# A change to a kernel

A Trainium2 kernel in Tile for eight cores. Each change is traced through the code before it is run; then its result is given, and at the end why.

## The reference

~~~python
import numpy as np
import jax
import jax.numpy as jnp
def _softmax(x, axis=-1):
    return jax.nn.softmax(x, axis=axis)
def _gelu(x):
    return jax.nn.gelu(x, approximate=True)
def _silu(x):
    return jax.nn.silu(x)
def _sigmoid(x):
    return jax.nn.sigmoid(x)
def _layernorm(x, axis=-1, eps=1e-05):
    m = jnp.mean(x, axis=axis, keepdims=True)
    v = jnp.var(x, axis=axis, keepdims=True)
    return (x - m) / jnp.sqrt(v + eps)
def _scatter_add(tgt, idx, src, axis=0):
    return tgt.at[idx].add(src)
def _segment_sum(src, seg, n):
    return jax.ops.segment_sum(src, seg, n)
kernel_name = 'mk_seq_preln_d1_jaxref_r8_8ba3ef'
def setup_float32(seed: int=0):
    np.random.seed(seed)
    _w = jnp.asarray
    def _L0_attn_setup():
        import jax, jax.numpy as jnp
        import numpy as np
        B, S, IN_DIM, D_MODEL, NUM_HEADS = (4, 256, 128, 128, 16)
        HEAD_DIM = D_MODEL // NUM_HEADS
        CAUSAL = True
        NEG = -9000000000000000.0
        def _xavier(key, shape):
            fan_out, fan_in = shape
            limit = (6.0 / (fan_in + fan_out)) ** 0.5
            return jax.random.uniform(key, shape, jnp.float32, -limit, limit)
        key = jax.random.key(0)
        ks = jax.random.split(key, 5)
        x = jax.random.normal(ks[0], (B, S, IN_DIM), jnp.float32)
        Wq = _xavier(ks[1], (D_MODEL, IN_DIM))
        Wk = _xavier(ks[2], (D_MODEL, IN_DIM))
        Wv = _xavier(ks[3], (D_MODEL, IN_DIM))
        Wo = _xavier(ks[4], (D_MODEL, D_MODEL))
        bq = jnp.zeros((D_MODEL,), jnp.float32)
        bk = jnp.zeros((D_MODEL,), jnp.float32)
        bv = jnp.zeros((D_MODEL,), jnp.float32)
        bo = jnp.zeros((D_MODEL,), jnp.float32)
        return {'x': x, 'Wq': Wq, 'bq': bq, 'Wk': Wk, 'bk': bk, 'Wv': Wv, 'bv': bv, 'Wo': Wo, 'bo': bo}
    _L0_attn_in = _L0_attn_setup()
    def _L0_ffn_setup():
        import jax, jax.numpy as jnp
        import numpy as np
        D_MODEL, FF_DIM = (128, 256)
        N_SHARED, N_ROUTED, TOP_K = (1, 8, 2)
        BATCH, SEQ = (2, 256)
        key = jax.random.key(0)
        ks = jax.random.split(key, 8)
        init = lambda k, shape: jax.random.normal(k, shape, jnp.float32) * 0.02
        x = jax.random.normal(ks[0], (BATCH, SEQ, D_MODEL), jnp.float32)
        Wg = init(ks[1], (D_MODEL, N_ROUTED))
        Ws1 = init(ks[2], (D_MODEL, FF_DIM))
        Ws3 = init(ks[3], (D_MODEL, FF_DIM))
        Ws2 = init(ks[4], (FF_DIM, D_MODEL))
        We1 = init(ks[5], (N_ROUTED, D_MODEL, FF_DIM))
        We3 = init(ks[6], (N_ROUTED, D_MODEL, FF_DIM))
        We2 = init(ks[7], (N_ROUTED, FF_DIM, D_MODEL))
        return {'x': x, 'Wg': Wg, 'Ws1': Ws1, 'Ws3': Ws3, 'Ws2': Ws2, 'We1': We1, 'We3': We3, 'We2': We2}
    _L0_ffn_in = _L0_ffn_setup()
    _d = {'L0_attn_x': _L0_attn_in['x'], 'L0_attn_Wq': _L0_attn_in['Wq'], 'L0_attn_bq': _L0_attn_in['bq'], 'L0_attn_Wk': _L0_attn_in['Wk'], 'L0_attn_bk': _L0_attn_in['bk'], 'L0_attn_Wv': _L0_attn_in['Wv'], 'L0_attn_bv': _L0_attn_in['bv'], 'L0_attn_Wo': _L0_attn_in['Wo'], 'L0_attn_bo': _L0_attn_in['bo'], 'L0_ffn_Wg': _L0_ffn_in['Wg'], 'L0_ffn_Ws1': _L0_ffn_in['Ws1'], 'L0_ffn_Ws3': _L0_ffn_in['Ws3'], 'L0_ffn_Ws2': _L0_ffn_in['Ws2'], 'L0_ffn_We1': _L0_ffn_in['We1'], 'L0_ffn_We3': _L0_ffn_in['We3'], 'L0_ffn_We2': _L0_ffn_in['We2']}
    _x0 = _d['L0_attn_x']
    _d['L0_attn_x'] = jax.random.normal(jax.random.fold_in(jax.random.key(0), 1), (4, 1024, 128), dtype=_x0.dtype)
    del _x0
    return _d
def reference_float32(L0_attn_x, L0_attn_Wq, L0_attn_bq, L0_attn_Wk, L0_attn_bk, L0_attn_Wv, L0_attn_bv, L0_attn_Wo, L0_attn_bo, L0_ffn_Wg, L0_ffn_Ws1, L0_ffn_Ws3, L0_ffn_Ws2, L0_ffn_We1, L0_ffn_We3, L0_ffn_We2):
    def _L0_attn_ref(x, Wq, bq, Wk, bk, Wv, bv, Wo, bo):
        import jax, jax.numpy as jnp
        import numpy as np
        B, S, IN_DIM, D_MODEL, NUM_HEADS = (4, 256, 128, 128, 16)
        HEAD_DIM = D_MODEL // NUM_HEADS
        CAUSAL = True
        NEG = -9000000000000000.0
        def _xavier(key, shape):
            fan_out, fan_in = shape
            limit = (6.0 / (fan_in + fan_out)) ** 0.5
            return jax.random.uniform(key, shape, jnp.float32, -limit, limit)
        batch, seq, _ = x.shape
        q = x @ Wq.T + bq
        k = x @ Wk.T + bk
        v = x @ Wv.T + bv
        def split(t):
            return t.reshape(batch, seq, NUM_HEADS, HEAD_DIM).transpose(0, 2, 1, 3)
        q, k, v = (split(q), split(k), split(v))
        scores = jnp.einsum('bhqd,bhkd->bhqk', q, k) / jnp.sqrt(jnp.float32(HEAD_DIM))
        if CAUSAL:
            mask = jnp.tril(jnp.ones((seq, seq), bool))
            scores = jnp.where(mask, scores, jnp.float32(NEG))
        attn = jax.nn.softmax(scores, axis=-1)
        out = jnp.einsum('bhqk,bhkd->bhqd', attn, v)
        out = out.transpose(0, 2, 1, 3).reshape(batch, seq, D_MODEL)
        return out @ Wo.T + bo
    def _L0_ffn_ref(x, Wg, Ws1, Ws3, Ws2, We1, We3, We2):
        import jax, jax.numpy as jnp
        import numpy as np
        D_MODEL, FF_DIM = (128, 256)
        N_SHARED, N_ROUTED, TOP_K = (1, 8, 2)
        BATCH, SEQ = (2, 256)
        B, S, d = x.shape
        E = Wg.shape[1]
        xf = x.reshape(-1, d)
        T = xf.shape[0]
        gates = jax.nn.sigmoid(xf @ Wg)
        vals, idx = jax.lax.top_k(gates, TOP_K)
        vals = vals / vals.sum(axis=-1, keepdims=True)
        w = jnp.zeros((T, E), x.dtype).at[jnp.arange(T)[:, None], idx].add(vals)
        shared = jax.nn.silu(xf @ Ws1) * (xf @ Ws3) @ Ws2
        h = jax.nn.silu(jnp.einsum('td,edf->tef', xf, We1)) * jnp.einsum('td,edf->tef', xf, We3)
        routed = jnp.einsum('tef,efd,te->td', h, We2, w)
        out = (shared + routed) / (N_SHARED + TOP_K)
        return out.reshape(B, S, d)
    x = L0_attn_x
    x = x + _L0_attn_ref(_layernorm(x, axis=-1), L0_attn_Wq, L0_attn_bq, L0_attn_Wk, L0_attn_bk, L0_attn_Wv, L0_attn_bv, L0_attn_Wo, L0_attn_bo)
    x = x + _L0_ffn_ref(_layernorm(x, axis=-1), L0_ffn_Wg, L0_ffn_Ws1, L0_ffn_Ws3, L0_ffn_Ws2, L0_ffn_We1, L0_ffn_We3, L0_ffn_We2)
    return x
_drawn_inputs = setup_float32
def setup_float32(seed=0):
    import zlib
    import numpy as np
    out = dict(_drawn_inputs(seed))
    spreads = {'L0_attn_bq': (0.0, 0.664),
     'L0_attn_bk': (0.0, 0.8),
     'L0_attn_bv': (0.0, 0.1),
     'L0_attn_bo': (0.0, 0.1)}
    factors = {'L0_ffn_Wg': 8.0,
     'L0_ffn_Ws1': 8.0,
     'L0_ffn_Ws3': 8.0,
     'L0_ffn_Ws2': 8.0,
     'L0_ffn_We1': 8.0,
     'L0_ffn_We3': 8.0,
     'L0_ffn_We2': 8.0}
    for name, (base, spread) in spreads.items():
        noise = np.random.default_rng([zlib.crc32(name.encode()), seed]).standard_normal(out[name].shape)
        drawn = base * np.exp(spread * noise) if base else spread * noise
        out[name] = jnp.asarray(drawn.astype(out[name].dtype))
    for name, factor in factors.items():
        out[name] = (out[name] * factor).astype(out[name].dtype)
    return out
def setup_inputs():
    return {k: jnp.asarray(v).astype(jnp.bfloat16) for k, v in setup_float32(0).items()}
def reference(**inputs):
    out = reference_float32(**{k: v.astype(jnp.float32) for k, v in inputs.items()})
    return jax.tree.map(lambda v: v.astype(jnp.bfloat16), out)
~~~

## The kernel

This version passes the check below.

~~~python
from contextlib import ExitStack
import ml_dtypes
import numpy as np
from concourse import bass, mybir
BF = mybir.dt.bfloat16
FH = mybir.dt.float16
F32 = mybir.dt.float32
ACT = mybir.ActivationFunctionType
ALU = mybir.AluOpType
ENG = mybir.EngineType
EPS = 1e-5
H, NS = 16, 4
MASKED = -60000.0
SCALE = 1.0 / float(np.sqrt(8.0))
def input_shard_spec():
    return {"L0_attn_x": (("core_a", "core_b"), None, None)}
def kernel(tc, ins, outs):
    nc = tc.nc
    out = outs[0]
    x = ins["L0_attn_x"]
    par = nc.gpsimd.partition_id() & 1
    par_pe = {}
    k = np.arange(128)[:, None]
    i = np.arange(64)[None, :]
    masks = np.stack([np.where(k <= 2 * i + p, 0.0, MASKED) for p in range(2)], 0).astype(np.float16)
    mask_d = nc.inline_tensor(masks, name="causal_masks")
    hm = np.zeros((128, H, 128), np.float16)
    for h in range(H):
        hm[8 * h : 8 * h + 8, h, :] = 1.0
    hm_d = nc.inline_tensor(hm, name="head_masks")
    eyes = np.stack([np.eye(128, dtype=ml_dtypes.bfloat16).view(np.float16), np.eye(128, dtype=np.float16)], 1)
    id_d = nc.inline_tensor(eyes, name="idents_bf_fh")
    sel = np.zeros((8, 8, 128), np.float16)
    for e in range(8):
        sel[e, e, :] = 1.0
    sel_d = nc.inline_tensor(sel, name="expert_sel")
    with ExitStack() as st:
        cp = st.enter_context(tc.sbuf_pool(name="const", bufs=1))
        wk = st.enter_context(tc.sbuf_pool(name="work", bufs=2))
        pp = st.enter_context(tc.sbuf_pool(name="probs", bufs=8))
        sm = st.enter_context(tc.sbuf_pool(name="small", bufs=4))
        ff = st.enter_context(tc.sbuf_pool(name="ffn", bufs=4))
        psS = st.enter_context(tc.psum_pool(name="psS", bufs=2))
        psA = st.enter_context(tc.psum_pool(name="psA", bufs=1))
        fb = st.enter_context(tc.sbuf_pool(name="ffnb", bufs=18))
        tl = st.enter_context(tc.sbuf_pool(name="tail", bufs=10))
        psH = st.enter_context(tc.psum_pool(name="psH", bufs=2))
        x_sb = cp.tile([128, 8, 128], BF, name="x_sb")
        xv = x[0].rearrange("(s p) d -> p s d", p=128)
        idents = cp.tile([128, 2, 128], FH, name="idents")
        ident, idh = idents[:, 0, :].bitcast(BF), idents[:, 1, :]
        wraw = cp.tile([128, 4, 128], BF, name="wraw")
        bqk = cp.tile([128, 2], BF, name="bqk")
        hmask = cp.tile([128, H, 128], FH, name="hmask")
        bvo = cp.tile([128, 2, 128], BF, name="bvo")
        cmask = cp.tile([128, 64], FH, name="cmask")
        xq = cp.tile([128, NS, 128], BF, name="xq")
        wg = cp.tile([128, 8], BF, name="wg")
        esel = cp.tile([8, 8, 128], FH, name="esel")
        w1 = cp.tile([128, 9, 256], BF, name="w1")
        w3 = cp.tile([128, 9, 256], BF, name="w3")
        w2 = cp.tile([128, 9, 2, 128], BF, name="w2")
        def attn_in(nm):
            return ins["L0_attn_" + nm]
        def ffn_in(nm):
            return ins["L0_ffn_" + nm]
        nc.sync.dma_start(out=x_sb[:, 0:2, :], in_=xv[:, 0:2, :])
        nc.scalar.dma_start(out=idents[:], in_=id_d[:, :, :])
        nc.sync.dma_start(out=wraw[:, 0, :], in_=attn_in("Wq")[:, :])
        nc.scalar.dma_start(out=wraw[:, 1, :], in_=attn_in("Wk")[:, :])
        nc.sync.dma_start(out=hmask[:, 0:8, :], in_=hm_d[:, 0:8, :])
        nc.sync.dma_start(out=bqk[:, 0:1], in_=attn_in("bq")[:, None])
        nc.sync.dma_start(out=bqk[:, 1:2], in_=attn_in("bk")[:, None])
        nc.gpsimd.dma_start(out=cmask[:], in_=mask_d[bass.ds(par, 1), :, :].rearrange("o k i -> (o k) i"))
        nc.sync.dma_start(out=x_sb[:, 2:4, :], in_=xv[:, 2:4, :])
        nc.sync.dma_start(out=wraw[:, 2, :], in_=attn_in("Wv")[:, :])
        nc.sync.dma_start(out=bvo[:, 0, :], in_=attn_in("bv")[None, :].to_broadcast([128, 128]))
        nc.sync.dma_start(out=hmask[:, 8:16, :], in_=hm_d[:, 8:16, :])
        nc.sync.dma_start(out=x_sb[:, 4:8, :], in_=xv[:, 4:8, :])
        nc.sync.dma_start(out=wraw[:, 3, :], in_=attn_in("Wo")[:, :])
        nc.sync.dma_start(out=bvo[:, 1, :], in_=attn_in("bo")[None, :].to_broadcast([128, 128]))
        nc.gpsimd.dma_start(
            out=xq[:], in_=x[0].rearrange("(j p t) d -> p j t d", p=128, t=2)[:, :, bass.ds(par, 1), :].rearrange("p j t d -> p j (t d)")
        )
        nc.sync.dma_start(out=wg[:], in_=ffn_in("Wg")[:, :])
        nc.sync.dma_start(out=esel[:], in_=sel_d[:, :, :])
        nc.sync.dma_start(out=w1[:, 8, :], in_=ffn_in("Ws1")[:, :])
        nc.sync.dma_start(out=w3[:, 8, :], in_=ffn_in("Ws3")[:, :])
        nc.sync.dma_start(out=w2[:, 8], in_=ffn_in("Ws2").rearrange("(c f) d -> f c d", f=128))
        nc.sync.dma_start(out=w1[:, 0:8, :], in_=ffn_in("We1").rearrange("e d f -> d e f"))
        nc.sync.dma_start(out=w3[:, 0:8, :], in_=ffn_in("We3").rearrange("e d f -> d e f"))
        for c in range(2):
            nc.sync.dma_start(out=w2[:, 0:8, c, :], in_=ffn_in("We2").rearrange("e (c f) d -> c f e d", f=128)[c])
        nhalf = cp.tile([128, 8], F32, name="nhalf")
        vaug = cp.tile([128, 8, H, 9], BF, name="vaug")
        bqkf = cp.tile([128, 2], F32, name="bqkf")
        idf = cp.tile([128, 128], F32, name="idf")
        wT = cp.tile([128, 3, 128], BF, name="wT")
        woT = cp.tile([128, 128], F32, name="woT")
        epst = cp.tile([128, 1], F32, name="epst")
        xn = cp.tile([128, 8, 128], FH, name="xn")
        xT = cp.tile([128, 8, 128], FH, name="xT")
        kT = cp.tile([128, 8, 128], FH, name="kT")
        qm = [cp.tile([128, H, 128], FH, name=f"qm{j}") for j in range(NS)]
        mv = cp.tile([128, 8, 2], F32, name="mv")
        rstd = cp.tile([128, 8], F32, name="rstd")
        xb = cp.tile([128, NS, 128], F32, name="xb")
        osb = [cp.tile([128, 128], BF, name=f"osb{j}") for j in range(NS)]
        every = [cp.tile([128, 8, 128], BF, name=f"every{j}") for j in range(NS)]
        xTq = xT[:].rearrange("p s t -> p (s t)").rearrange("p (j i t) -> p j i t", j=NS, t=2)
        sched = tc.manual_schedule(engines={ENG.PE, ENG.Activation, ENG.DVE, ENG.Pool})
        st.enter_context(sched)
        qs = {}
        def bn(src, mvt):
            stt = sm.tile([128, 6], F32, name="bnst")
            nc.vector.bn_stats(stt[:], src)
            nc.vector.bn_aggr(mvt, stt[:])
        def p_stats(j):
            stt = sm.tile([128, 2, 6], F32, name="bnst2")
            for n in range(2):
                nc.vector.bn_stats(stt[:, n, :], x_sb[:, 2 * j + n, :])
            for n in range(2):
                nc.vector.bn_aggr(mv[:, 2 * j + n, :], stt[:, n, :])
        def p_rstd_pool(j):
            sl = slice(2 * j, 2 * j + 2)
            ve = sm.tile([128, 2], F32, name="ve")
            nc.vector.tensor_scalar_add(ve[:], mv[:, sl, 1], EPS)
            nc.gpsimd.tensor_tensor(rstd[:, sl], ve[:], nhalf[:, 0:2], ALU.pow)
        def p_xn(j, eng):
            for s in (2 * j, 2 * j + 1):
                eng.tensor_scalar(xn[:, s, :], x_sb[:, s, :], mv[:, s, 0:1], rstd[:, s : s + 1], ALU.subtract, ALU.mult)
        def p_xT_mm(j):
            pt = psH.tile([128, 2, 128], FH, tag="hg", name="pt")
            for s in (2 * j, 2 * j + 1):
                nc.tensor.transpose(pt[:, s - 2 * j, :], xn[:, s, :], idh)
            return pt
        def p_xT_cp(j, pt):
            nc.vector.tensor_copy(xT[:, 2 * j : 2 * j + 2, :], pt[:])
        def p_qk_mm(j):
            pk = psH.tile([128, 512], F32, tag="hg", name="pk")
            nc.tensor.matmul(pk[:, 0:128], wT[:, 0, :], xTq[:, j, :, bass.ds(par_pe[0], 1)], start=True, stop=True)
            nc.tensor.matmul(pk[:, 256:512], wT[:, 1, :], xT[:, 2 * j : 2 * j + 2, :], start=True, stop=True)
            return pk
        def p_qk_cp(j, pk):
            q = wk.tile([128, 128], FH, name="q")
            qs[j] = q
            nc.vector.tensor_scalar_add(q[:], pk[:, 0:128], bqkf[:, 0:1])
            kp = pk[:, 256:512].rearrange("p (s t) -> p s t", s=2)
            kt = kT[:, 2 * j : 2 * j + 2, :]
            if j < 2:
                nc.scalar.activation(kt, kp, ACT.Identity, bias=bqkf[:, 1:2])
            else:
                nc.vector.tensor_scalar_add(kt, kp, bqkf[:, 1:2])
        def p_qm(j, eng, h0, n):
            eng.tensor_tensor(qm[j][:, h0 : h0 + n, :], qs[j][:].unsqueeze(1).to_broadcast([128, n, 128]), hmask[:, h0 : h0 + n, :], ALU.mult)
        def p_v_mm(j):
            pv_ = psH.tile([128, 2, 128], F32, tag="hg", name="pvp")
            for s in (2 * j, 2 * j + 1):
                nc.tensor.matmul(pv_[:, s - 2 * j, :], xT[:, s, :], wT[:, 2, :], start=True, stop=True)
            return pv_
        def p_v_cp(j, pv_):
            for s in (2 * j, 2 * j + 1):
                nc.vector.tensor_tensor(
                    vaug[:, s, :, 0:8],
                    pv_[:, s - 2 * j, :].rearrange("p (h d) -> p h d", h=H),
                    bvo[:, 0, :].rearrange("p (h d) -> p h d", h=H),
                    ALU.add,
                )
        def p_wT_mm(n):
            pw = psH.tile([128, 128], BF, tag="hg", name="pw")
            nc.tensor.transpose(pw[:], wraw[:, n, :], ident)
            return pw
        def p_wT_cp(n, pw):
            nc.vector.tensor_copy(woT[:] if n == 3 else wT[:, n, :], pw[:])
        units = []
        for j in range(NS):
            order = [2 * j, 2 * j + 1] + list(range(2 * j))
            for kb in order:
                if kb == 2 * j + 1:
                    units.append((j, kb, list(range(16)), 64))
                else:
                    units.append((j, kb, list(range(8)), 0))
                    units.append((j, kb, list(range(8, 16)), 0))
        n_u = len(units)
        s_tiles, p_tiles, pv_t = {}, {}, {}
        last_of = {j: max(u for u in range(n_u) if units[u][0] == j) for j in range(NS)}
        pv_left = {j: sum(len(un[2]) for un in units if un[0] == j) for j in range(NS)}
        pv_first = {j: True for j in range(NS)}
        def e_qk(u):
            j, kb, heads, c0 = units[u]
            n = len(heads)
            s = psS.tile([128, 1024], F32, tag="S", name="S")
            s_tiles[u] = s
            for g in range(2):
                hs = heads[g * n // 2 : (g + 1) * n // 2]
                m = kb >= 2 * j
                nc.tensor.matmul(
                    s[:, 512 * g : 512 * (g + 1)], kT[:, kb, :], qm[j][:, hs[0] : hs[-1] + 1, c0:128], start=True, stop=not m
                )
                if m:
                    sv = s[:, 512 * g : 512 * (g + 1)].rearrange("p (h q) -> p h q", h=n // 2)[:, :, 0:64]
                    nc.tensor.matmul(sv, idh, cmask[:].unsqueeze(1).to_broadcast([128, n // 2, 64]), start=False, stop=True)
        def e_exp(u):
            j, kb, heads, c0 = units[u]
            n, w = len(heads), 128 - c0
            p = pp.tile([128, n, w], BF, tag="P", name="P")
            p_tiles[u] = p
            nc.scalar.activation(p[:], s_tiles.pop(u)[:].rearrange("p (h q) -> p h q", h=n), ACT.Exp, scale=SCALE)
        def e_pv(u):
            j, kb, heads, c0 = units[u]
            if j not in pv_t:
                pv_t[j] = psA.tile([128, H, 9], F32, tag="pv", name="pv")
            p = p_tiles.pop(u)
            for a, h in enumerate(heads):
                pv_left[j] -= 1
                nc.tensor.matmul(
                    pv_t[j][c0:128, h, :], p[:, a, :], vaug[:, kb, h, :], start=pv_first[j], stop=pv_left[j] == 0, skip_group_check=True
                )
                pv_first[j] = False
        x1s, x2Ts, ys = {}, {}, {}
        def misc(shape, dt, name):
            return psA.tile(shape, dt, tag="misc", name=name)
        attn = {}
        def normalise(j):
            pv = pv_t[j]
            rl = sm.tile([128, H], F32, name="rl")
            a = wk.tile([128, H, 8], F32, name="a")
            attn[j] = a
            return [
                lambda: nc.vector.reciprocal(rl[:], pv[:, :, 8]),
                lambda: nc.vector.tensor_tensor(a[:], pv[:, :, 0:8], rl[:].unsqueeze(2).to_broadcast([128, H, 8]), ALU.mult),
            ]
        def g_post(j):
            a = attn[j]
            aT = wk.tile([128, 128], F32, name="aT")
            pt = []
            def tr_a():
                pt.append(misc([128, 128], F32, "pat"))
                nc.tensor.transpose(pt[0][:], a[:].rearrange("p h d -> p (h d)"), idf[:])
            yield [tr_a, lambda: nc.vector.tensor_copy(aT[:], pt[0][:])]
            po = misc([128, 128], F32, "po")
            nc.tensor.matmul(po[:], aT[:], woT[:], start=True, stop=True)
            yield None
            x1 = wk.tile([128, 128], F32, name="x1")
            x1s[j] = x1
            mv2 = sm.tile([128, 2], F32, name="mv2")
            stt = sm.tile([128, 6], F32, name="bnst")
            ve = sm.tile([128, 1], F32, name="ve2")
            yield [
                lambda: nc.vector.tensor_tensor(x1[:], po[:], xb[:, j, :], ALU.add),
                lambda: nc.vector.bn_stats(stt[:], x1[:]),
                lambda: nc.vector.bn_aggr(mv2[:], stt[:]),
                lambda: nc.vector.tensor_scalar_add(ve[:], mv2[:, 1:2], EPS),
            ]
            r2 = sm.tile([128, 1], F32, name="r2")
            nc.gpsimd.tensor_tensor(r2[:], ve[:], nhalf[:, 0:1], ALU.pow)
            yield None
            xn2 = wk.tile([128, 128], FH, name="xn2")
            x2T = wk.tile([128, 9, 128], FH, name="x2T")
            x2Ts[j] = x2T
            pt2 = []
            def tr_x():
                pt2.append(misc([128, 128], FH, "pt2"))
                nc.tensor.transpose(pt2[0][:], xn2[:], idh)
            yield [
                lambda: nc.vector.tensor_scalar(xn2[:], x1[:], mv2[:, 0:1], r2[:], ALU.subtract, ALU.mult),
                tr_x,
                lambda: nc.vector.tensor_copy(x2T[:, 8, :], pt2[0][:]),
            ]
            pg = misc([128, 8], F32, "pg")
            pgs[j] = pg
            nc.tensor.matmul(pg[:], x2T[:, 8, :], wg[:], start=True, stop=True)
            yield None
        pgs, ths = {}, {}
        def e_gate(j):
            ths[j] = sm.tile([128, 8], F32, name="th")
            nc.scalar.activation(ths[j][:], pgs.pop(j)[:], ACT.Tanh, scale=0.5)
        def topk(th, dt):
            g = sm.tile([128, 8], F32, name="g")
            m8 = sm.tile([128, 8], F32, name="m8")
            den = sm.tile([128, 1], F32, name="den")
            rest = sm.tile([128, 8], F32, name="rest")
            rden = sm.tile([128, 1], F32, name="rden")
            seln = sm.tile([128, 8], F32, name="seln")
            wgt = sm.tile([128, 8], dt, name="wgt")
            return wgt, [
                lambda: nc.vector.tensor_scalar(g[:], th[:], 0.5, 0.5, ALU.mult, ALU.add),
                lambda: nc.vector.max(m8[:], g[:]),
                lambda: nc.vector.memset(m8[:, 2:8], -1.0),
                lambda: nc.vector.tensor_tensor(den[:], m8[:, 0:1], m8[:, 1:2], ALU.add),
                lambda: nc.vector.match_replace(rest[:], m8[:], g[:], 0.0),
                lambda: nc.vector.reciprocal(rden[:], den[:]),
                lambda: nc.vector.tensor_tensor(seln[:], g[:], rest[:], ALU.subtract),
                lambda: nc.vector.tensor_scalar(wgt[:], seln[:], rden[:], None, ALU.mult),
            ]
        def g_route(j):
            wgt, ops = topk(ths[j], FH)
            yield ops[:4]
            yield None
            yield ops[4:]
            pwt = misc([8, 128], FH, "pwt")
            nc.tensor.transpose(pwt[:], wgt[:], idh)
            yield None
            wgT = sm.tile([8, 128], FH, name="wgT")
            yield [lambda: nc.vector.tensor_copy(wgT[:], pwt[:])]
            x2T = x2Ts[j]
            for c in range(2):
                pb = misc([128, 4, 128], F32, "pb")
                for e in range(4):
                    nc.tensor.matmul(pb[:, e, :], esel[:, 4 * c + e, :], wgT[:], start=True, stop=True)
                yield None
                yield [
                    lambda pb=pb, c=c: nc.vector.tensor_tensor(
                        x2T[:, 4 * c : 4 * c + 4, :], pb[:], x2T[:, 8, :].unsqueeze(1).to_broadcast([128, 4, 128]), ALU.mult
                    )
                ]
                todo.extend((j, e) for e in range(4 * c, 4 * c + 4))
            yield None
        def run(gen):
            for r in gen:
                for op in r or ():
                    op()
        def mm_h(o, j, e):
            for f in range(2):
                nc.tensor.matmul(o[:, f, :], w1[:, e, 128 * f : 128 * f + 128], x2Ts[j][:, 8, :], start=True, stop=True)
        def mm_g(o, j, e):
            for f in range(2):
                nc.tensor.matmul(o[:, f, :], w3[:, e, 128 * f : 128 * f + 128], x2Ts[j][:, e, :], start=True, stop=True)
        def mm_y(j, b, e, first, last):
            for f in range(2):
                nc.tensor.matmul(ys[j][:], b[:, f, :], w2[:, e, f, :], start=first and f == 0, stop=last and f == 1)
        ORDER = (8, 0, 1, 2, 3, 4, 5, 6, 7)
        prods = {}
        y_done = []
        def f_mm(j, e):
            hg = psH.tile([128, 2, 2, 128], F32, tag="hg", name="hg")
            mm_h(hg[:, 0], j, e)
            mm_g(hg[:, 1], j, e)
            return hg
        def f_tanh(hg):
            t = ff.tile([128, 2, 128], BF, name="t")
            nc.scalar.activation(t[:], hg[:, 0], ACT.Tanh, scale=0.5)
            return t
        def f_prod(j, e, hg, t):
            a = ff.tile([128, 2, 128], BF, name="fa")
            b = fb.tile([128, 2, 128], BF, name="fb")
            prods[j, e] = b[:]
            return [
                lambda: nc.vector.scalar_tensor_tensor(a[:], t[:], 1.0, hg[:, 0], ALU.add, ALU.mult),
                lambda: nc.vector.tensor_tensor(b[:], a[:], hg[:, 1], ALU.mult),
            ]
        def y_part(last):
            return (8, 0, 1, 2, 3) if last == 3 else (4, 5, 6, 7)
        def y_begin(j, last):
            ys[j] = misc([128, 128], F32, "y")
            es = y_part(last)
            for e in es:
                mm_y(j, prods[j, e], e, e == es[0], e == es[-1])
        def y_end(j, last):
            nxt = osb[j] if last == 7 else wk.tile([128, 128], F32, name="x1y")
            nc.vector.scalar_tensor_tensor(nxt[:], ys[j][:], 1.0 / 6.0, x1s[j][:], ALU.mult, ALU.add)
            x1s[j] = nxt
            y_done.append((j, last))
        def e_out(j, k):
            nc.vector.scalar_tensor_tensor(osb[j][:], ys[j][:], k, x1s[j][:], ALU.mult, ALU.add)
        def wide_h(s, j, es):
            for n, e in enumerate(es):
                mm_h(s[:, n], j, e)
        def wide_g(s, j, es):
            for n, e in enumerate(es):
                mm_g(s[:, n], j, e)
        def wide_silu(h, es):
            a = tl.tile([128, len(es), 2, 128], BF, tag="tsilu", name="tsilu")
            nc.scalar.activation(a[:], h[:, 0 : len(es)], ACT.Silu)
            return a
        def wide_prod(a, g, j, es, k):
            b = tl.tile([128, len(es), 2, 128], BF, tag="tprod", name="tprod")
            nc.vector.scalar_tensor_tensor(b[:], a[:], k, g[:, 0 : len(es)], ALU.mult, ALU.mult)
            for n, e in enumerate(es):
                prods[j, e] = b[:, n]
        def wide_tile():
            s = psS.tile([128, 2, 2, 2, 128], F32, tag="S", name="S")
            return s[:, 0], s[:, 1]
        def tail(j, jp, left):
            jobs = [left[n : n + 2] for n in range(0, len(left), 2)]
            assert len(jobs) <= 4 and left[-1] == 7
            live, rest = [], [e for e in ORDER if e in (4, 5, 6, 7) or (jp, 3) not in y_done]
            for op in normalise(j):
                op()
            post = g_post(j)
            def stage():
                for op in next(post):
                    op()
                next(post)
            def job():
                if jobs:
                    es = jobs.pop(0)
                    h, g = wide_tile()
                    wide_h(h, jp, es)
                    wide_g(g, jp, es)
                    live.append((es, g, wide_silu(h, es)))
            def job_end():
                if live:
                    es, g, a = live.pop(0)
                    wide_prod(a, g, jp, es, 2.0)
            stage()
            job()
            job()
            stage()
            job_end()
            job()
            stage()
            job_end()
            e_gate(j)
            h_t, g_t, silu = {}, {}, {}
            def e_h(es, h, g):
                h_t[es], g_t[es] = h, g
                wide_h(h, j, es)
                silu[es] = wide_silu(h, es)
            def e_g(es):
                for n, e in enumerate(es):
                    for f in range(2):
                        nc.tensor.matmul(
                            g_t[es][:, n, f, :], w3[:, e, 128 * f : 128 * f + 128], x2Ts[j][:, 8, :], start=True, stop=True
                        )
            P = ((0, 1), (2, 3), (4, 5), (6, 7))
            e_h(P[0], *wide_tile())
            e_g(P[0])
            job_end()
            job()
            wgt, ops = topk(ths[j], F32)
            for op in ops:
                op()
            if jobs or len(live):
                job_end()
            e_h(P[1], *wide_tile())
            e_g(P[1])
            e_h(P[2], *[psH.tile([128, 2, 2, 128], F32, tag="hg", name="hg45")[:] for _ in range(2)])
            e_g(P[2])
            ys[jp] = misc([128, 128], F32, "y_prev")
            for e in rest:
                mm_y(jp, prods[jp, e], e, e == rest[0], e == 7)
            wide_prod(silu[P[0]], g_t[P[0]], j, P[0], 1.0)
            Y, scaled = {}, {}
            def e_Y(es, tag):
                Y[es] = psA.tile([128, 2, 128], F32, tag=tag, name="Y")
                for n, e in enumerate(es):
                    for f in range(2):
                        nc.tensor.matmul(Y[es][:, n, :], prods[j, e][:, f, :], w2[:, e, f, :], start=f == 0, stop=f == 1)
            def e_scale(es):
                for n, e in enumerate(es):
                    scaled[e] = wk.tile([128, 128], FH, name=f"scaled{e}")
                    nc.scalar.activation(scaled[e][:], Y[es][:, n, :], ACT.Identity, scale=wgt[:, e : e + 1])
            e_h(P[3], *wide_tile())
            e_g(P[3])
            e_Y(P[0], "pv")
            e_out(jp, 1.0 / 6.0)
            send(jp)
            wide_prod(silu[P[1]], g_t[P[1]], j, P[1], 1.0)
            e_scale(P[0])
            y3 = psS.tile([128, 2, 2, 2, 128], F32, tag="S", name="y3")
            ys[j] = y3[:, 0, 0, 0, :]
            def e_acc(es):
                for e in es:
                    nc.tensor.matmul(ys[j][:], idh, scaled[e][:], start=e == 0, stop=False)
            e_Y(P[1], "misc")
            wide_prod(silu[P[2]], g_t[P[2]], j, P[2], 1.0)
            hg8 = psH.tile([128, 2, 1, 2, 128], F32, tag="hg", name="hg8")
            e_h((8,), hg8[:, 0], hg8[:, 1])
            e_g((8,))
            e_acc(P[0])
            e_scale(P[1])
            wide_prod(silu[P[3]], g_t[P[3]], j, P[3], 1.0)
            e_Y(P[2], "pv")
            e_acc(P[1])
            e_scale(P[2])
            wide_prod(silu[(8,)], g_t[(8,)], j, (8,), 1.0)
            e_Y(P[3], "misc")
            e_acc(P[2])
            e_scale(P[3])
            for f in range(2):
                nc.tensor.matmul(ys[j][:], prods[j, 8][:, f, :], w2[:, 8, f, :], start=False, stop=False)
            for e in P[3]:
                nc.tensor.matmul(ys[j][:], idh, scaled[e][:], start=False, stop=e == 7)
            nc.vector.scalar_tensor_tensor(osb[j][:], ys[j][:], 1.0 / 3.0, x1s[j][:], ALU.mult, ALU.add)
        ov = out.rearrange("b (j p t) d -> j p b t d", j=NS, t=2)
        def send(j):
            inc = cc.remote_dma_broadcast_einops(every[j][:], osb[j][:], remote_sem=cc.sems[j], repeat="R p f -> S p R f")
            cc.wait_inc(cc.sems[j], inc, acquire=[every[j][:]])
            nc.sync.dma_start(out=ov[j], in_=every[j][:].rearrange("p (b t) d -> p b t d", t=2))
        cc = st.enter_context(tc.collective(replica_groups=[list(range(8))], shared_outs=[e[:] for e in every], sems=NS))
        warm = cp.tile([128, 512], FH, name="warm")
        nc.vector.memset(warm[:], 0.0)
        nc.vector.memset(epst[:], EPS)
        nc.gpsimd.memset(nhalf[:], -0.5)
        nc.gpsimd.memset(vaug[:, :, :, 8:9], 1.0)
        nc.gpsimd.tensor_copy(idf[:], ident)
        wps = psA.tile([128, 512], F32, tag="misc", name="wps")
        def warm_up(n, w=512):
            for _ in range(n):
                nc.tensor.matmul(wps[:, 0:w], warm[:, 0:128], warm[:, 0:w], start=True, stop=True)
        warm_up(4)
        par_pe[0] = nc.tensor.partition_id() & 1
        warm_up(1)
        p_stats(0)
        sd = sm.tile([128, 2], F32, name="sd")
        nc.scalar.activation(sd[:], mv[:, 0:2, 1], ACT.Sqrt, bias=epst[:])
        nc.vector.reciprocal(rstd[:, 0:2], sd[:])
        pw = psH.tile([128, 2, 128], BF, tag="hg", name="pwqk")
        for n in range(2):
            nc.tensor.transpose(pw[:, n, :], wraw[:, n, :], ident)
            warm_up(3, 128)
        nc.scalar.copy(wT[:, 0:2, :], pw[:])
        nc.scalar.preload_act_table(ACT.Exp)
        p_xn(0, nc.vector)
        pt = p_xT_mm(0)
        warm_up(4, 128)
        p_xT_cp(0, pt)
        p_stats(1)
        p_rstd_pool(1)
        nc.vector.tensor_copy(bqkf[:], bqk[:])
        pk = p_qk_mm(0)
        warm_up(4)
        p_qk_cp(0, pk)
        p_qm(0, nc.vector, 0, 4)
        p_qm(0, nc.vector, 4, 4)
        e_qk(0)
        p_xn(1, nc.vector)
        pt = p_xT_mm(1)
        p_qm(0, nc.vector, 8, 8)
        e_qk(1)
        p_xT_cp(1, pt)
        pk = p_qk_mm(1)
        e_exp(0)
        e_exp(1)
        p_qk_cp(1, pk)
        e_qk(2)
        pw = p_wT_mm(2)
        p_qm(1, nc.vector, 0, 4)
        p_qm(1, nc.vector, 4, 4)
        p_wT_cp(2, pw)
        def g_prologue():
            yield [lambda: p_stats(2), lambda: p_rstd_pool(2)]
            pvp0 = p_v_mm(0)
            yield None
            yield [lambda: p_v_cp(0, pvp0), lambda: p_qm(1, nc.vector, 8, 8)]
            pw = p_wT_mm(3)
            yield None
            nc.gpsimd.tensor_tensor(xb[:], xq[:], bvo[:, 1, :].unsqueeze(1).to_broadcast([128, NS, 128]), ALU.add)
            yield [lambda: p_xn(2, nc.vector), lambda: p_wT_cp(3, pw)]
            pvp1 = p_v_mm(1)
            pt2 = p_xT_mm(2)
            yield None
            yield [lambda: p_xT_cp(2, pt2), lambda: p_v_cp(1, pvp1)]
            pk2 = p_qk_mm(2)
            yield None
            yield [lambda: p_qk_cp(2, pk2), lambda: p_stats(3), lambda: p_rstd_pool(3)]
            pvp2 = p_v_mm(2)
            yield None
            p_qm(2, nc.gpsimd, 0, 4)
            yield [lambda: p_v_cp(2, pvp2)]
            yield None
            p_qm(2, nc.gpsimd, 4, 4)
            yield [lambda: p_xn(3, nc.vector)]
            yield None
            p_qm(2, nc.gpsimd, 8, 4)
            yield []
            pt3 = p_xT_mm(3)
            yield None
            p_qm(2, nc.gpsimd, 12, 4)
            yield [lambda: p_xT_cp(3, pt3)]
            yield None
            yield []
            pk3 = p_qk_mm(3)
            yield None
            yield [lambda: p_qk_cp(3, pk3)]
            yield None
            p_qm(3, nc.gpsimd, 0, 4)
            yield []
            pvp3 = p_v_mm(3)
            yield None
            yield [lambda: p_v_cp(3, pvp3)]
            for g in range(4, H, 4):
                p_qm(3, nc.gpsimd, g, 4)
                yield None
                yield []
            yield None
        todo = []
        def g_slot_post(j):
            yield from g_post(j)
            todo.append((j, 8))
            yield from g_route(j)
        def resume(queue):
            while queue:
                r = next(queue[0], "end")
                if r != "end":
                    return r
                queue.pop(0)
            return None
        def weave(streams):
            streams = [list(x) for x in streams if x]
            while streams:
                for x in streams:
                    x.pop(0)()
                streams = [x for x in streams if x]
        pros, posts = [g_prologue()], []
        pend_pv, flight, cooked, y_jobs, y_live, phase, fin = [], [], [], [], None, "dve", []
        for u in range(n_u):
            if u > 1:
                e_exp(u)
            ready = cooked
            cooked = [(j, e, hg, f_tanh(hg)) for j, e, hg in flight]
            for j in list(pgs):
                e_gate(j)
            if 3 <= u + 1 < n_u:
                e_qk(u + 1)
            fresh = any(w >= 0 and units[w][0] != units[u][0] for w in (u - 1, u - 2))
            pend_pv.append((u + (3 if fresh else 2 if u < 8 else 1), u))
            streams = [normalise(j) for j in fin]
            posts.extend(g_slot_post(j) for j in fin)
            fin = []
            for dl, v in sorted(pend_pv):
                if dl <= u:
                    e_pv(v)
                    pend_pv.remove((dl, v))
                    if pv_left[units[v][0]] == 0 and units[v][0] < NS - 1:
                        fin.append(units[v][0])
            if y_live:
                streams.append([lambda: y_end(*y_live)])
            if phase == "dve" and posts:
                streams.append(resume(posts))
                phase = "pe" if posts else "dve"
            done = []
            streams = [[f for x in streams if x for f in x]]
            for j, e, hg, t in ready:
                streams.append(f_prod(j, e, hg, t))
                if e in (3, 7):
                    done.append((j, e))
            streams.append(resume(pros))
            weave(streams)
            if y_live and y_live[1] == 7:
                send(y_live[0])
            y_live = None
            if y_jobs:
                y_live = y_jobs.pop(0)
                y_begin(*y_live)
            elif phase == "pe":
                resume(posts)
                phase = "dve"
            resume(pros)
            y_jobs.extend(done)
            flight = []
            if todo and u < n_u - 2:
                j, e = todo.pop(0)
                flight.append((j, e, f_mm(j, e)))
        nc.scalar.preload_act_table_set("silu_and_others")
        for dl, v in sorted(pend_pv):
            e_pv(v)
        assert not flight
        for j, e, hg, t in cooked:
            for op in f_prod(j, e, hg, t):
                op()
        if y_live:
            y_end(*y_live)
        assert not posts and all(j == NS - 2 for j, e in todo), (len(posts), y_jobs, todo)
        tail(NS - 1, NS - 2, [e for j, e in todo])
        send(NS - 1)
~~~

## The check

Each version is built for the chip and then run in the instruction-level simulator with its race detector on. The run must end, and the outputs must be finite and agree with the reference within bounds. A version can fail by a data race, a semaphore race, a deadlock, NaN or inf, wrong values, a read of memory that it has not written, or a refusal by the build. The simulator fills memory that was never written with NaN and refuses most reads of bytes that still belong to an earlier tile. Tile gives a tile its slot at its first write; tiles of one tag take their slots in the order in which the code first writes them, while other ready work may be reordered; a deadlock over slots is found when the kernel is built.

## Change 1, to the kernel above

~~~diff
--- before.py
+++ after.py
@@ -39,11 +39,10 @@
         wk = st.enter_context(tc.sbuf_pool(name="work", bufs=2))
         pp = st.enter_context(tc.sbuf_pool(name="probs", bufs=8))
         sm = st.enter_context(tc.sbuf_pool(name="small", bufs=4))
-        ff = st.enter_context(tc.sbuf_pool(name="ffn", bufs=4))
         psS = st.enter_context(tc.psum_pool(name="psS", bufs=2))
         psA = st.enter_context(tc.psum_pool(name="psA", bufs=1))
-        fb = st.enter_context(tc.sbuf_pool(name="ffnb", bufs=18))
-        tl = st.enter_context(tc.sbuf_pool(name="tail", bufs=10))
+        tl = st.enter_context(tc.sbuf_pool(name="tail", bufs=8))
+        x4 = st.enter_context(tc.sbuf_pool(name="x2", bufs=NS))
         psH = st.enter_context(tc.psum_pool(name="psH", bufs=2))
         x_sb = cp.tile([128, 8, 128], BF, name="x_sb")
         xv = x[0].rearrange("(s p) d -> p s d", p=128)
@@ -241,7 +240,7 @@
             po = misc([128, 128], F32, "po")
             nc.tensor.matmul(po[:], aT[:], woT[:], start=True, stop=True)
             yield None
-            x1 = wk.tile([128, 128], F32, name="x1")
+            x1 = tl.tile([128, 128], F32, tag="x1", name="x1")
             x1s[j] = x1
             mv2 = sm.tile([128, 2], F32, name="mv2")
             stt = sm.tile([128, 6], F32, name="bnst")
@@ -256,7 +255,7 @@
             nc.gpsimd.tensor_tensor(r2[:], ve[:], nhalf[:, 0:1], ALU.pow)
             yield None
             xn2 = wk.tile([128, 128], FH, name="xn2")
-            x2T = wk.tile([128, 9, 128], FH, name="x2T")
+            x2T = x4.tile([128, 9, 128], FH, tag="x2T", name="x2T")
             x2Ts[j] = x2T
             pt2 = []
             def tr_x():
@@ -314,12 +313,7 @@
                         x2T[:, 4 * c : 4 * c + 4, :], pb[:], x2T[:, 8, :].unsqueeze(1).to_broadcast([128, 4, 128]), ALU.mult
                     )
                 ]
-                todo.extend((j, e) for e in range(4 * c, 4 * c + 4))
-            yield None
-        def run(gen):
-            for r in gen:
-                for op in r or ():
-                    op()
+            yield None
         def mm_h(o, j, e):
             for f in range(2):
                 nc.tensor.matmul(o[:, f, :], w1[:, e, 128 * f : 128 * f + 128], x2Ts[j][:, 8, :], start=True, stop=True)
@@ -329,40 +323,7 @@
         def mm_y(j, b, e, first, last):
             for f in range(2):
                 nc.tensor.matmul(ys[j][:], b[:, f, :], w2[:, e, f, :], start=first and f == 0, stop=last and f == 1)
-        ORDER = (8, 0, 1, 2, 3, 4, 5, 6, 7)
         prods = {}
-        y_done = []
-        def f_mm(j, e):
-            hg = psH.tile([128, 2, 2, 128], F32, tag="hg", name="hg")
-            mm_h(hg[:, 0], j, e)
-            mm_g(hg[:, 1], j, e)
-            return hg
-        def f_tanh(hg):
-            t = ff.tile([128, 2, 128], BF, name="t")
-            nc.scalar.activation(t[:], hg[:, 0], ACT.Tanh, scale=0.5)
-            return t
-        def f_prod(j, e, hg, t):
-            a = ff.tile([128, 2, 128], BF, name="fa")
-            b = fb.tile([128, 2, 128], BF, name="fb")
-            prods[j, e] = b[:]
-            return [
-                lambda: nc.vector.scalar_tensor_tensor(a[:], t[:], 1.0, hg[:, 0], ALU.add, ALU.mult),
-                lambda: nc.vector.tensor_tensor(b[:], a[:], hg[:, 1], ALU.mult),
-            ]
-        def y_part(last):
-            return (8, 0, 1, 2, 3) if last == 3 else (4, 5, 6, 7)
-        def y_begin(j, last):
-            ys[j] = misc([128, 128], F32, "y")
-            es = y_part(last)
-            for e in es:
-                mm_y(j, prods[j, e], e, e == es[0], e == es[-1])
-        def y_end(j, last):
-            nxt = osb[j] if last == 7 else wk.tile([128, 128], F32, name="x1y")
-            nc.vector.scalar_tensor_tensor(nxt[:], ys[j][:], 1.0 / 6.0, x1s[j][:], ALU.mult, ALU.add)
-            x1s[j] = nxt
-            y_done.append((j, last))
-        def e_out(j, k):
-            nc.vector.scalar_tensor_tensor(osb[j][:], ys[j][:], k, x1s[j][:], ALU.mult, ALU.add)
         def wide_h(s, j, es):
             for n, e in enumerate(es):
                 mm_h(s[:, n], j, e)
@@ -378,111 +339,46 @@
             nc.vector.scalar_tensor_tensor(b[:], a[:], k, g[:, 0 : len(es)], ALU.mult, ALU.mult)
             for n, e in enumerate(es):
                 prods[j, e] = b[:, n]
-        def wide_tile():
-            s = psS.tile([128, 2, 2, 2, 128], F32, tag="S", name="S")
-            return s[:, 0], s[:, 1]
-        def tail(j, jp, left):
-            jobs = [left[n : n + 2] for n in range(0, len(left), 2)]
-            assert len(jobs) <= 4 and left[-1] == 7
-            live, rest = [], [e for e in ORDER if e in (4, 5, 6, 7) or (jp, 3) not in y_done]
-            for op in normalise(j):
+        JOBS = ((8,), (0, 1), (2, 3), (4, 5), (6, 7))
+        def phase2():
+            jobs = [(j, es) for j in range(NS) for es in JOBS]
+            post = g_post(NS - 1)
+            route = None
+            def post_dve():
+                nonlocal route
+                if pgs:
+                    e_gate(NS - 1)
+                    route = g_route(NS - 1)
+                for op in next(route or post, None) or ():
+                    op()
+            def post_pe():
+                next(route or post, None)
+            def e_y(j, es):
+                if es == JOBS[0]:
+                    ys[j] = psA.tile([128, 128], F32, tag="misc" if j == 2 else "pv", name="y")
+                for e in es:
+                    mm_y(j, prods[j, e], e, e == 8, e == 7)
+                if es == JOBS[-1]:
+                    nc.vector.scalar_tensor_tensor(osb[j][:], ys[j][:], 1.0 / 3.0, x1s[j][:], ALU.mult, ALU.add)
+                    send(j)
+            for op in normalise(NS - 1):
                 op()
-            post = g_post(j)
-            def stage():
-                for op in next(post):
-                    op()
-                next(post)
-            def job():
-                if jobs:
-                    es = jobs.pop(0)
-                    h, g = wide_tile()
-                    wide_h(h, jp, es)
-                    wide_g(g, jp, es)
-                    live.append((es, g, wide_silu(h, es)))
-            def job_end():
-                if live:
-                    es, g, a = live.pop(0)
-                    wide_prod(a, g, jp, es, 2.0)
-            stage()
-            job()
-            job()
-            stage()
-            job_end()
-            job()
-            stage()
-            job_end()
-            e_gate(j)
-            h_t, g_t, silu = {}, {}, {}
-            def e_h(es, h, g):
-                h_t[es], g_t[es] = h, g
+            for n, (j, es) in enumerate(jobs):
+                if n % 3 < 2:
+                    s = psS.tile([128, 2, 2, 2, 128], F32, tag="S", name="hgw")
+                    h, g = s[:, 0], s[:, 1]
+                else:
+                    h, g = [psH.tile([128, 2, 2, 128], F32, tag="hg", name="hgw2")[:] for _ in range(2)]
                 wide_h(h, j, es)
-                silu[es] = wide_silu(h, es)
-            def e_g(es):
-                for n, e in enumerate(es):
-                    for f in range(2):
-                        nc.tensor.matmul(
-                            g_t[es][:, n, f, :], w3[:, e, 128 * f : 128 * f + 128], x2Ts[j][:, 8, :], start=True, stop=True
-                        )
-            P = ((0, 1), (2, 3), (4, 5), (6, 7))
-            e_h(P[0], *wide_tile())
-            e_g(P[0])
-            job_end()
-            job()
-            wgt, ops = topk(ths[j], F32)
-            for op in ops:
-                op()
-            if jobs or len(live):
-                job_end()
-            e_h(P[1], *wide_tile())
-            e_g(P[1])
-            e_h(P[2], *[psH.tile([128, 2, 2, 128], F32, tag="hg", name="hg45")[:] for _ in range(2)])
-            e_g(P[2])
-            ys[jp] = misc([128, 128], F32, "y_prev")
-            for e in rest:
-                mm_y(jp, prods[jp, e], e, e == rest[0], e == 7)
-            wide_prod(silu[P[0]], g_t[P[0]], j, P[0], 1.0)
-            Y, scaled = {}, {}
-            def e_Y(es, tag):
-                Y[es] = psA.tile([128, 2, 128], F32, tag=tag, name="Y")
-                for n, e in enumerate(es):
-                    for f in range(2):
-                        nc.tensor.matmul(Y[es][:, n, :], prods[j, e][:, f, :], w2[:, e, f, :], start=f == 0, stop=f == 1)
-            def e_scale(es):
-                for n, e in enumerate(es):
-                    scaled[e] = wk.tile([128, 128], FH, name=f"scaled{e}")
-                    nc.scalar.activation(scaled[e][:], Y[es][:, n, :], ACT.Identity, scale=wgt[:, e : e + 1])
-            e_h(P[3], *wide_tile())
-            e_g(P[3])
-            e_Y(P[0], "pv")
-            e_out(jp, 1.0 / 6.0)
-            send(jp)
-            wide_prod(silu[P[1]], g_t[P[1]], j, P[1], 1.0)
-            e_scale(P[0])
-            y3 = psS.tile([128, 2, 2, 2, 128], F32, tag="S", name="y3")
-            ys[j] = y3[:, 0, 0, 0, :]
-            def e_acc(es):
-                for e in es:
-                    nc.tensor.matmul(ys[j][:], idh, scaled[e][:], start=e == 0, stop=False)
-            e_Y(P[1], "misc")
-            wide_prod(silu[P[2]], g_t[P[2]], j, P[2], 1.0)
-            hg8 = psH.tile([128, 2, 1, 2, 128], F32, tag="hg", name="hg8")
-            e_h((8,), hg8[:, 0], hg8[:, 1])
-            e_g((8,))
-            e_acc(P[0])
-            e_scale(P[1])
-            wide_prod(silu[P[3]], g_t[P[3]], j, P[3], 1.0)
-            e_Y(P[2], "pv")
-            e_acc(P[1])
-            e_scale(P[2])
-            wide_prod(silu[(8,)], g_t[(8,)], j, (8,), 1.0)
-            e_Y(P[3], "misc")
-            e_acc(P[2])
-            e_scale(P[3])
-            for f in range(2):
-                nc.tensor.matmul(ys[j][:], prods[j, 8][:, f, :], w2[:, 8, f, :], start=False, stop=False)
-            for e in P[3]:
-                nc.tensor.matmul(ys[j][:], idh, scaled[e][:], start=False, stop=e == 7)
-            nc.vector.scalar_tensor_tensor(osb[j][:], ys[j][:], 1.0 / 3.0, x1s[j][:], ALU.mult, ALU.add)
+                wide_g(g, j, es)
+                a = wide_silu(h, es)
+                if n >= 2:
+                    e_y(*jobs[n - 2])
+                post_dve()
+                post_pe()
+                wide_prod(a, g, j, es, 1.0)
+            for n in (2, 1):
+                e_y(*jobs[-n])
         ov = out.rearrange("b (j p t) d -> j p b t d", j=NS, t=2)
         def send(j):
             inc = cc.remote_dma_broadcast_einops(every[j][:], osb[j][:], remote_sem=cc.sems[j], repeat="R p f -> S p R f")
@@ -585,10 +481,8 @@
                 yield None
                 yield []
             yield None
-        todo = []
         def g_slot_post(j):
             yield from g_post(j)
-            todo.append((j, 8))
             yield from g_route(j)
         def resume(queue):
             while queue:
@@ -604,12 +498,10 @@
                     x.pop(0)()
                 streams = [x for x in streams if x]
         pros, posts = [g_prologue()], []
-        pend_pv, flight, cooked, y_jobs, y_live, phase, fin = [], [], [], [], None, "dve", []
+        pend_pv, phase, fin = [], "dve", []
         for u in range(n_u):
             if u > 1:
                 e_exp(u)
-            ready = cooked
-            cooked = [(j, e, hg, f_tanh(hg)) for j, e, hg in flight]
             for j in list(pgs):
                 e_gate(j)
             if 3 <= u + 1 < n_u:
@@ -625,43 +517,17 @@
                     pend_pv.remove((dl, v))
                     if pv_left[units[v][0]] == 0 and units[v][0] < NS - 1:
                         fin.append(units[v][0])
-            if y_live:
-                streams.append([lambda: y_end(*y_live)])
             if phase == "dve" and posts:
                 streams.append(resume(posts))
                 phase = "pe" if posts else "dve"
-            done = []
-            streams = [[f for x in streams if x for f in x]]
-            for j, e, hg, t in ready:
-                streams.append(f_prod(j, e, hg, t))
-                if e in (3, 7):
-                    done.append((j, e))
             streams.append(resume(pros))
             weave(streams)
-            if y_live and y_live[1] == 7:
-                send(y_live[0])
-            y_live = None
-            if y_jobs:
-                y_live = y_jobs.pop(0)
-                y_begin(*y_live)
-            elif phase == "pe":
+            if phase == "pe":
                 resume(posts)
                 phase = "dve"
             resume(pros)
-            y_jobs.extend(done)
-            flight = []
-            if todo and u < n_u - 2:
-                j, e = todo.pop(0)
-                flight.append((j, e, f_mm(j, e)))
         nc.scalar.preload_act_table_set("silu_and_others")
         for dl, v in sorted(pend_pv):
             e_pv(v)
-        assert not flight
-        for j, e, hg, t in cooked:
-            for op in f_prod(j, e, hg, t):
-                op()
-        if y_live:
-            y_end(*y_live)
-        assert not posts and all(j == NS - 2 for j, e in todo), (len(posts), y_jobs, todo)
-        tail(NS - 1, NS - 2, [e for j, e in todo])
-        send(NS - 1)
+        assert not posts
+        phase2()
~~~

### Trace

1. The diff, in order.
 - Pools: `ff` and `fb` go, `tl` falls from 10 to 8 buffers, and `x4` is new with `bufs=NS`.
 - `x1` moves from `wk` to `tl`, and `x2T` from `wk` to `x4`.
 - `g_route` loses `todo.extend` and keeps a last `yield None`; `run` goes.
 - The slot-wise FFN helpers go (`f_mm`, `f_tanh`, `f_prod`, `y_begin`, `y_end`, `e_out`).
 - `wide_tile` and `tail` are replaced by `phase2`: PSUM tags `S`, `hg`, `pv`, `misc`; SBUF tags `tsilu`, `tprod`; four `send` calls.
 - The main loop loses `ready`, `cooked`, `flight`, the `y_live` work, and the line `streams = [[f for x in streams if x for f in x]]`.
 - The end of the kernel becomes `assert not posts` and `phase2()`.

2. Space. `x2T` takes 9·128·2 = 2304 bytes a slot, so four slots are 9216 against 4608 before. `x1` takes 8·512 = 4096 against 1024. Against that, `fb` gives back 18·512 = 9216, `ff` gives back 4096, and `tsilu` and `tprod` each lose two 1024-byte slots. SBUF use falls. PSUM: `S` is 4096 bytes a partition, so 2·2 banks; `pv` and `misc` take one each; `hg` takes 2. The total is 8 banks, exactly what exists.

3. Do `x1s` and `x2Ts` live until phase 2? Four blocks each write one `x1` and one `x2T`, into 8 and 4 slots. No slot is reused, so all four survive.

4. Steps of the post generators. `g_post` yields 6 times and `g_route` 10 times: ops[:4], None, ops[4:], None, the wgT copy, None, the mult for c=0, None, the mult for c=1, None. Each lands on alternating DVE and PE turns. In `phase2`, n=0, 1, 2 drain `g_post(3)`, and `pgs[3]` is set in the PE turn of n=2. At n=3 `e_gate` fills `ths[3]` and the route starts; n=7 writes x2T slots 4 to 7. Block 3's jobs start at n=15, so their operand is written by then.

5. Does `assert not posts` hold? The units number 3+7+11+15 = 36, and block 2's last is u=20. Its PV comes at u=21 and its post starts at u=22. Eight units take it to u=29, and the pop comes at u=30. The list is empty at the end.

6. PSUM slots in `phase2`. Job n=0 takes `S`, n=1 `S`, n=2 two `hg`, n=3 `S`. Each `wide_prod` is issued in its own trip, before the slot is wanted again. `y` for j=0 takes `pv` at n=2, after `normalise(3)` has read the PV result. `y` for j=2 takes `misc` at n=12, after the route is done at n=7. j=1 and j=3 take `pv` after the previous `y` is read by the `osb` instruction. No cycle appears.

7. Accumulation and values. `mm_y` starts at e==8, f==0 and stops at e==7, f==1, with 18 matmuls in a bank that no other group has open. `wide_silu` with k=1.0 and the factor 1/3 matches `(shared + routed) / 3`. The last two jobs are drained by `for n in (2, 1)`, since n=19 handles job 17. `prods` are read two trips later, well inside 8 slots.

8. The order inside one unit of the main loop. `streams = [normalise(j) for j in fin]` is one list and `streams.append(resume(posts))` another. The removed flattening line joined them head to tail into one list before `weave`. `weave` now receives them apart and runs `for x in streams: x.pop(0)()`, one operation from each in turn. Is there a unit in which both are present and depend on each other?

9. Block 0 by hand. Units 0, 1, 2 have deadlines 2, 3, 4. At u=4 `e_pv(2)` makes `pv_left[0]` zero and `fin` becomes [0]. At u=5 `normalise(0)` gives [reciprocal rl, tensor_tensor writing a]. `posts` was empty and is extended in the same unit; `phase` is "dve", so `resume(posts)` returns [tr_a, copy to aT] at once.

10. `weave` at u=5, round one: `nc.vector.reciprocal(rl[:], ...)`, then `tr_a`, which issues `nc.tensor.transpose(pt[0][:], a[:]...)`, then one prologue op if there is one. Round two: the `tensor_tensor` that writes `a[:]`, then the copy from `pt[0]`. The read of `a` is therefore traced before the only write of `a`.

11. Could a dependency still place the write first? Dependencies follow the order in which the accesses are traced, and PE and DVE are under `manual_schedule`. A read traced ahead of the write can at most make that write wait for it. `a` is `wk.tile([128, H, 8], F32, name="a")`, and for block 0 no earlier tile of that tag exists, so nothing has written the bytes. No other line writes `a`.

12. Other blocks. For block 1, `normalise` runs at u=11 while `posts` still holds block 0's generator, emptied at u=13; `tr_a` comes at u=13, after the write. Block 2 starts at u=22 with `posts` empty, and repeats the inversion. Block 3 runs `for op in normalise(NS - 1)` in full first and is sound.

13. Weighing. Space, banks, the `phase2` order and the arithmetic hold. The fault in step 10 is certain on every schedule and comes early, at u=5: the PE transpose reads an attention tile that has no write before it. Non-finite values downstream would be only a consequence. The forecast is a read of memory never written.

Verdict before the run: it reads memory that it has not written, or goes out of bounds (chance of passing: 3 in 100).

### Result

The version produced NaN or inf.

~~~text
concourse.bass_interp.WorkerFailure: Worker process crashed during simulation: 1 (exit code 1), 2 (exit code 1), 3 (exit code 1), 4 (exit code 1), 5 (exit code 1), 6 (exit code 1), 7 (exit code 1), 8 (exit code 1)
Worker 1 raised bass_rust.NonfiniteError: pat_402 has 16384 nan elements, 100%
(The other workers' errors are in this exception's `raised`, and on stderr.)
~~~

## Trying a fix

Step 10 found this fault: `pat_402` is the `misc` tile named `pat`, and its 16384 elements are the 128 by 128 output of `tr_a`, whose source `a` is still unwritten. Restoring the removed flattening line puts both `normalise` operations first, for blocks 0 and 2 alike.

~~~diff
--- before.py
+++ after.py
@@ -521,4 +521,5 @@
                 streams.append(resume(posts))
                 phase = "pe" if posts else "dve"
+            streams = [[f for x in streams if x for f in x]]
             streams.append(resume(pros))
             weave(streams)
~~~

The joined list puts the reciprocal and the write of `a` before `tr_a`, while prologue operations still alternate with it. An empty or None entry is dropped by the list expression or by `weave`. No tile or byte is added. The remaining risk is a fault in `phase2` that the NaN hid; its 16 post steps, `y` slots and 20 jobs recount correctly, so a pass is likely. Chance of passing: 92 in 100.

The patched version passed the check.

The run confirms that the restored order removes the NaN and that the rest of the change passes with it; the patched version was not run on a chip. The patch cures the fault. For block 1 the joined list adds no order that its data needs, since its two dependent parts already fall in different units. It gives up the alternation between the `normalise` and post streams, and keeps that with the prologue.

## Why change 1 failed

The rule comes from the code: `weave` issues separate streams in alternation, and under this manual schedule a read is ordered only after writes traced before it. Before the change, `streams = [[f for x in streams if x for f in x]]` protected these lines: it chained both operations of `normalise` ahead of the post's first operation.

On a chip the harm is real by the printed code, though not run: the transpose of block 0 would take leftover SBUF bytes, and block 2, where the same inversion occurs, would not use its own attention values.

The trace in hindsight. The cause was right, but the forecast named another kind of failure than the one reported. Steps 8 to 10 decided it. Step 13 misses the report in "The forecast is a read of memory never written": the check raised `NonfiniteError`, on the NaN which that read carried into PSUM. The recount holds for the 36 units, the deadlines 2, 3, 4, the 16 yields over eight units, and the starts at u=5, 13 and 22. The trace named no second fault. The patched version passed with the rest of the change in place, which settles the doubts about space, banks and the order in `phase2` (steps 2 to 7) for this check.

To carry over. When a change to an interleaving scheduler deletes a line that joins operation lists, run the interleave by hand, round by round, for each unit where two lists depend on each other, and check that every write is issued before its read. Where a tile never written is read, also follow the NaN fill into the first result computed from it, since the check may report it there.
